# A change to a kernel

A Trainium2 kernel in raw Bass. Each change is traced through the code before it is run; then its result is given, and at the end why.

## The inputs

From the reference program:

~~~python
kernel_name = 'mk_early_fusion_d1_tok_img768_r4_27a20b'
~~~

The reference program's inputs, by name, type and shape:

~~~text
x: float32 [16, 3, 112, 112]
txt: float32 [16, 128, 192]
L0_tok_W: float32 [768, 192]
L0_tok_b: float32 [192]
L0_tok_cls_token: float32 [1, 1, 192]
L0_attn_w_qkv: float32 [576, 192]
L0_attn_b_qkv: float32 [576]
L0_attn_w_out: float32 [192, 192]
L0_attn_b_out: float32 [192]
L0_ffn_router_w: float32 [8, 192]
L0_ffn_probe_w: float32 [24, 192]
L0_ffn_router_emb: float32 [8, 24]
L0_ffn_fatigue: float32 [8]
L0_ffn_energy: float32 [8]
L0_ffn_w_fast1: float32 [8, 192, 768]
L0_ffn_w_slow1: float32 [8, 192, 768]
L0_ffn_h_fast1: float32 [8, 192, 768]
L0_ffn_m_gate1: float32 [8]
L0_ffn_b1: float32 [8, 768]
L0_ffn_w_fast2: float32 [8, 768, 192]
L0_ffn_w_slow2: float32 [8, 768, 192]
L0_ffn_h_fast2: float32 [8, 768, 192]
L0_ffn_m_gate2: float32 [8]
L0_ffn_b2: float32 [8, 192]
~~~

## The kernel

This version passes the check below. Parts that the changes do not touch are left out, as marked.

~~~python
from contextlib import ExitStack
import numpy as np
import concourse.bass as bass
from concourse import mybir
F32 = mybir.dt.float32
F32R = mybir.dt.float32r
I32 = mybir.dt.int32
U32 = mybir.dt.uint32
ALU = mybir.AluOpType
ACT = mybir.ActivationFunctionType
AX = mybir.AxisListType
B = 16
PS = 16
GRID = 7
NPATCH = GRID * GRID
TXT = 128
T = 1 + NPATCH + TXT
HT = T // 2
N = B * T
C = 192
CA, CT = 128, 64
NH, HD = 12, 16
PAIRS = NH // 2
UNITS = 2 * PAIRS
UR = 4
KC = 3 * PS * PS // 128
E, H, TOPK, DR = 8, 768, 2, 24
HC = H // 128
CAP = N + 128
BLOCKS = (TOPK * N + E * 127) // 128
LIST_TILES = -(-N // 128)
ROWS = E * CAP + 8 * 128
WCOLS = 2 * H + HC * C
ROW = C + 2
OW = -(-3 * T // 32) * 32
RC = 2 * E + DR
SCALE = HD ** -0.5
NTOK = B * GRID
K_ID, K_TRI = 0, 128
K_ONE = K_TRI + HT
K_DESC = K_ONE + 128
K_BASE = K_DESC + 4 * E
K_TOK = K_BASE + 4 * E
K_JJ = K_TOK + 4
K_KK = K_JJ + BLOCKS
K_CUM = K_KK + LIST_TILES
K_COLS = K_CUM + E * E
def shape_constants():
    c = np.zeros((128, K_COLS), np.float32)
    c[:, K_ID:K_ID + 128] = np.eye(128)
    c[:HT, K_TRI:K_TRI + HT] = np.triu(np.ones((HT, HT)), 1)
    c[:, K_ONE:K_ONE + 128] = 1
    c[:, K_DESC:K_DESC + 4 * E] = np.tile(E - np.arange(E), 4)
    c[:, K_BASE:K_BASE + 4 * E] = np.tile(CAP * np.arange(E), 4)
    p = np.arange(128)
    for i in range(4):
        c[:, K_TOK + i] = (i // 2) * T + (i % 2) * HT + p
    c[:, K_JJ:K_JJ + BLOCKS] = np.arange(BLOCKS)
    c[:, K_KK:K_KK + LIST_TILES] = 128 * np.arange(LIST_TILES)
    c[:, K_CUM:K_CUM + E * E] = np.tril(np.ones((E, E))).ravel()
    sel = np.zeros((2, PAIRS, 2, T), np.float32)
    sel[0, :, 0], sel[1, :, 1] = 1, 1
    empty = np.zeros((128, ROW), np.float32)
    empty[:, C + 1] = (N + p).astype(np.uint32).view(np.float32)
    return {"shape_consts": c, "head_select": sel, "empty_slots": empty}
def build_program(nc, x, txt, tok_w, tok_b, cls, w_qkv, b_qkv, w_out, b_out, router_w, probe_w, router_emb,
                  fatigue, energy, w_fast1, w_slow1, h_fast1, m_gate1, b1, w_fast2, w_slow2, h_fast2,
                  m_gate2, b2, shape_consts, head_select, empty_slots, out):
    ctx = ExitStack()
    with ctx:
        def sb(name, shape, dt=F32):
            return ctx.enter_context(nc.sbuf_tensor(name, shape, dt))
        def pb(name, shape, dt=F32):
            return ctx.enter_context(nc.psum_tensor(name, shape, dt))
        def sem(name):
            return ctx.enter_context(nc.semaphore(name))
        def sems(name, n):
            return [sem(f"{name}{i}") for i in range(n)]
        h_dram = nc.dram_tensor("h_tokens", [N, C], F32, kind="Internal").ap()
        qk_dram = [nc.dram_tensor(f"qk_split{i}", [2, 3, 2 * HD, PAIRS * T], F32, kind="Internal").ap() for i in range(2)]
        m_dram = [nc.dram_tensor(f"neg_max{i}", [2 * NH, HT], F32, kind="Internal").ap() for i in range(2)]
        emb_dram = nc.dram_tensor("patch_rows", [B * GRID, GRID, C], F32, kind="Internal").ap()
        slots_dram = nc.dram_tensor("slots", [ROWS, ROW], F32, kind="Internal").ap()
        kon = sb("kon", [128, K_COLS])
        ident = kon[:, K_ID:K_ID + 128]
        empty = sb("empty", [128, ROW])
        experts = sb("experts", [128, E, WCOLS])
        stage_s = sb("stage_s", [128, WCOLS])
# ... lines 89 to 125 left out
        osum = sb("osum", [128, OW // 32])
        xn2 = sb("xn2", [HT, 2, 2, C])
        xn2T = sb("xn2T", [128, 2, T])
        rt = sb("rt", [HT, 4, RC])
        rsq = sb("rsq", [HT, 4, DR])
        rss = sb("rss", [HT, 4])
        rnm = sb("rnm", [HT, 4])
        rinv = sb("rinv", [HT, 4])
        lg = sb("lg", [HT, 4, E])
        lg2 = sb("lg2", [HT, 4, E])
        top = sb("top", [HT, 2, 4])
        cand = sb("cand", [HT, 4, E])
        cmx = sb("cmx", [HT, 4])
        hot = sb("hot", [HT, 2, 4, E])
        cum = sb("cum", [HT, 5, E])
        dlt = sb("dlt", [HT, 4])
        edl = sb("edl", [HT, 4])
        gates = sb("gates", [HT, 2, 4])
        rank = sb("rank", [HT, 4, E])
        rsel = sb("rsel", [HT, 2, 4, E])
        rowf = sb("rowf", [HT, 2, 4])
        rowi = sb("rowi", [HT, 2, 4], U32)
        tokf = sb("tokf", [HT, 4])
        slot_rows = sb("slot_rows", [HT, 4, 2, ROW])
        cnt = sb("cnt", [1, E])
        tcmp = sb("tcmp", [1, E, LIST_TILES])
        nblk = sb("nblk", [1, E])
        tcum = sb("tcum", [1, E, E])
        ends = sb("ends", [1, E])
        tge = sb("tge", [1, BLOCKS, E])
        twt = sb("twt", [1, E])
        trow = sb("trow", [1, BLOCKS, E])
        tabf = sb("tabf", [1, 2 * BLOCKS + E])
        tabi = sb("tabi", [1, 2 * BLOCKS + E], I32)
        xs = [sb(f"xs{i}", [128, ROW]) for i in range(4)]
        sxa = [sb(f"sxa{i}", [128, 128]) for i in range(2)]
        sxt = [sb(f"sxt{i}", [CT + 1, 128]) for i in range(2)]
        relu = [stage_s[:, 0:H], stage_s[:, H:2 * H]]
        hid = [stage_h[:, 0:H], stage_h[:, H:2 * H]]
# ... lines 165 to 174 left out
        def p_rank(): return pV[0:HT, 464:464 + 4 * E]
# ... lines 176 to 194 left out
        (nm_floor, nm_inv, align_ok, lin_ok, lg_ok, lg2_ok, cum_cp, cum_ok, rank_ok, den_ok, gate0_ok, gate1_ok, rsel_ok,
         rowf_ok) = (sem(n) for n in ("nm_floor", "nm_inv", "align_ok", "lin_ok", "lg_ok", "lg2_ok", "cum_cp", "cum_ok",
                                      "rank_ok", "den_ok", "gate0_ok", "gate1_ok", "rsel_ok", "rowf_ok"))
        pick_max, pick_eq, pick_order, pick_best, hot_ok = (sems(n, 2) for n in (
            "pick_max", "pick_eq", "pick_order", "pick_best", "hot_ok"))
        (dl_ok, ed_ok, rank_ps, row_ok, sc_done, wprep) = (sem(n) for n in (
            "dl_ok", "ed_ok", "rank_ps", "row_ok", "sc_done", "wprep"))
        slot_cp, settled = sem("slot_cp"), sem("settled")
        cnt_ps, tab_ok, tch, pad_done = (sem(n) for n in ("cnt_ps", "tab_ok", "tch", "pad_done"))
        (sx_ps, sx_ok, u_ps, relu_ok, hid_ok, hT_ps, hT_a, hT_v, y2_ps, ys_ok, yg_ok, add_done) = (
# ... lines 205 to 207 left out
        FIRST, LAST = -1, B + 6
        LOOP0, LOOP1 = 4, 7
        WARM_FILL, WARM_DRAIN = 22, 14
        S0 = 3
        def settle(eng):
            eng.sem_inc(settled, 1)
        def run_steps(eng, step):
            for s in range(FIRST, 2 * LOOP0):
                step(s // 2, s % 2, s)
            with eng.Fori(LOOP0, LOOP1) as t:
                step(t, 0, None)
                step(t, 1, None)
            for s in range(2 * LOOP1, LAST + 1):
                step(s // 2, s % 2, s)
        def batch(q, par, off, s):
            if s is not None and not 0 <= s + off < B:
                return None
            return q + (par + off) // 2, (par + off) % 2
        def n(b, back=0):
            return 2 * b[0] + b[1] + 1 - back
        def un(b, u, back=0):
            return UNITS // UR * (n(b, back) - 1) + u // UR + 1
        def first(b, k=1):
            return isinstance(b[0], int) and 2 * b[0] + b[1] < k
        def expert_loads(dst, wA, wB, e):
            ee = bass.ds(e, 1)
            A = wA[ee].rearrange("a k h -> (a k) h")
            return ((dst[:, 0:H], A[0:CA, :]), (dst[0:CT, H:2 * H], A[CA:C, :]),
                    (dst[:, 2 * H:].rearrange("p (k c) -> p k c", k=HC), wB[ee].rearrange("a (k p) c -> p (a k) c", p=128)))
        def expert(e):
            return experts[:, bass.ds(e, 1), :].rearrange("p a w -> p (a w)")
        xp3 = experts[0:NTOK, 4:6, :].rearrange("p a w -> p (a w)")[:, 0:3 * PS * PS * GRID]
        xq3 = experts[0:NTOK, 6:8, :].rearrange("p a w -> p (a w)")[:, 0:3 * PS * PS * GRID]
# ... lines 241 to 254 left out
        PRE_LO = (2, 4)
        PRE_X = PRE_LO[1] + 2
        PRE_SS = PRE_X + 2
        PRE_EMBN = PRE_SS + 5
        PRE_NT = PRE_EMBN + 1
        PRE_V = PRE_NT + 4
        PRE_STAGE, PRE_T, PRE_G = 11, 5, 3
        def patch_views(c):
            src = xp3[:, c * PS * PS * GRID:(c + 1) * PS * PS * GRID].rearrange("p (i w j) -> p w i j", i=PS, w=GRID)
            return src, xq3.rearrange("p (w c i j) -> p w c i j", w=GRID, c=3, i=PS)[:, :, c]
        block = ctx.enter_context(nc.Block())
        @block.sync
        def _(sp):
# ... lines 268 to 272 left out
            sp.dma_start(hd3[:, 0, :], cls[0].to_broadcast([B, C])).then_inc(s_hd, 16)
            sp.dma_start(hd3[:, 1 + NPATCH:T, :], txt).then_inc(s_hd, 16)
            sp.dma_start(r_in, router_w).then_inc(s_sm, 16)
            sp.dma_start(pr_in, probe_w).then_inc(s_sm, 16)
            sp.dma_start(em_in, router_emb).then_inc(s_sm, 16)
            sp.dma_start(fe_in[:, 0:E], energy.rearrange("(a n) -> a n", a=1).to_broadcast([HT, E])).then_inc(s_sm, 16)
            sp.dma_start(fe_in[:, E:2 * E], fatigue.rearrange("(a n) -> a n", a=1).to_broadcast([HT, E])).then_inc(s_sm, 16)
            sp.dma_start(mg[:, 0, :], m_gate1.rearrange("(a n) -> a n", a=1).to_broadcast([128, E])).then_inc(s_sm, 16)
            sp.dma_start(mg[:, 1, :], m_gate2.rearrange("(a n) -> a n", a=1).to_broadcast([128, E])).then_inc(s_sm, 16)
            sp.dma_start(b2_bc[:], b2.rearrange("(a e) n -> a (e n)", a=1).to_broadcast([128, E * C]).rearrange(
                "p (e n) -> p e n", e=E)).then_inc(s_sm, 16)
            for a in range(2):
                sp.dma_start(bv_bc[:, a, :], b_qkv[2 * C:3 * C].rearrange("(a n) -> a n", a=1).to_broadcast([HT, C])).then_inc(s_sm, 16)
            sp.dma_start(empty[:], empty_slots).then_inc(s_sm, 16)
            sp.wait_ge(s_sm, 16 * small_loads)
            sp.dma_start(slots_dram[E * CAP:, :].rearrange("(k p) c -> p k c", p=128),
                         empty[:].unsqueeze(1).to_broadcast([128, 8, ROW])).then_inc(s_dummy, 16)
            sp.dma_start(out[N:N + 128, :], empty[:, 0:C]).then_inc(s_dummy, 16)
            sp.wait_ge(emb_ok, GRID)
            hdp = hd3[:, 1:1 + NPATCH, :].rearrange("b (h w) c -> b h w c", h=GRID)
            sp.dma_start(emb_dram, emb).then_inc(s_emb_st, 16)
            sp.wait_ge(s_emb_st, 16)
            sp.dma_start(hd3[:, 1:1 + NPATCH, :], emb_dram.rearrange("(b h) w c -> b (h w) c", h=GRID)).then_inc(s_hd, 16)
            sp.wait_ge(s_hd, 48)
            def load_hA(b):
                if not first(b, 2):
                    sp.wait_ge(xn_ok, n(b, 2))
                sp.dma_start(hA[b[1]][:], h_dram[bass.ds((2 * b[0] + b[1]) * T, T), :].rearrange(
                    "(a p) c -> p a c", a=2)).then_inc(hA_in[b[1]], 16)
            def load_fast(e):
                for dst, src in expert_loads(expert(e), w_fast1, w_fast2, e):
                    sp.dma_start(dst, src).then_inc(fast_in, 16)
                sp.dma_start(experts[CT:CT + 1, bass.ds(e, 1), H:2 * H].rearrange("p a w -> p (a w)"),
                             b1[bass.ds(e, 1), :]).then_inc(fast_in, 16)
            def load_slow(e):
                for dst, src in expert_loads(stage_s, w_slow1, w_slow2, e):
                    sp.dma_start(dst, src).then_inc(slow_in, 16)
            def step(q, par, s):
# ... lines 311 to 315 left out
                if bk:
                    if not first(bk, 2):
                        sp.wait_ge(xn2_ok, n(bk, 2))
                        settle(sp)
                        sp.wait_ge(h2_out[bk[1]], 16 * bk[0])
                    sp.dma_start(hR[bk[1]][:], h_dram[bass.ds((2 * bk[0] + bk[1]) * T, T), :].rearrange(
                        "(a p) c -> p a c", a=2)).then_inc(hR_in[bk[1]], 16)
                if r1:
                    sp.wait_ge(h2_ok, n(r1))
                    sp.dma_start(out[bass.ds((2 * r1[0] + r1[1]) * T, T), :].rearrange("(a p) c -> p a c", a=2),
                                 hR[r1[1]][:]).then_inc(h2_out[r1[1]], 16)
                if par == 0 and (s is None or 0 <= s < 2 * E):
# ... lines 328 to 337 left out
                if f:
                    d = qk_dram[f[1]]
                    sp.wait_ge(qk_hi_ok, 3 * n(f))
                    settle(sp)
                    if not first(f, 2):
                        sp.wait_ge(qk_in[f[1]], 64 * f[0])
                        settle(sp)
# ... lines 345 to 348 left out
                        sp.dma_start(d_rows(i, g), qk_rows(qk_hi, i)).then_inc(qk_out[f[1]], 16)
                    sp.wait_ge(qk_lo_ok, 3 * n(f))
                    for i, g in ((0, 1), (1, 2)):
                        sp.dma_start(d_rows(i, g), qk_rows(qk_lo, i)).then_inc(qk_out[f[1]], 16)
                if par == 0 and (s is None or 0 < s < 2 * E):
                    sp.wait_ge(wprep, q)
                    load_slow(q)
            run_steps(sp, step)
            sp.wait_ge(tab_ok, 1)
            for e in range(E):
                row = sp.value_load(tabi[0:1, 2 * BLOCKS + e:2 * BLOCKS + e + 1], min_val=0, max_val=E * CAP)
                sp.dma_start(slots_dram[bass.ds(row, 128), :], empty[:]).then_inc(pad_done, 16)
            sp.wait_ge(pad_done, 16 * E)
            sp.wait_ge(sc_done, 16 * TOPK * 2 * B)
            def load_tile(j, r, guard):
                row = sp.value_load(tabi[0:1, bass.ds(j, 1)], min_val=0, max_val=ROWS - 128)
                if guard:
                    sp.wait_ge(add_done, 16 * (j - 3))
                sp.dma_start(xs[r][:], slots_dram[bass.ds(row, 128), :]).then_inc(xs_in[r], 16)
            for r in range(4):
                load_tile(r, r, False)
            with sp.Fori(1, BLOCKS // 4) as t:
                for r in range(4):
                    load_tile(4 * t + r, r, True)
            for p in range(2):
                sp.wait_ge(h2_out[p], 16 * B // 2)
        @block.tensor
        def _(pe):
            mm = nc.tensor.matmul
            tr = nc.tensor.transpose
            def keep_warm(k, bank=pX):
                for _ in range(k):
                    mm(bank[:, 0:128], ident, ident, start=True, stop=True)
# ... lines 382 to 397 left out
            def transpose_patches(w):
                banks = pS if w % 2 == 0 else (pQ, pR)
                if w > 1:
                    pe.wait_ge(patch_ta, w - 1)
                    pe.wait_ge(patch_tv, w - 1)
                for k in range(KC):
                    c0 = (w * KC + k) * 128
                    last = tr(banks[k // 3][:, (k % 3) * NTOK:(k % 3 + 1) * NTOK], xq3[:, c0:c0 + 128], ident[0:NTOK, 0:NTOK])
                last.then_inc(patch_tr, 1)
# ... lines 407 to 428 left out
            def step(q, par, s):
# ... lines 430 to 461 left out
                for u in range(UNITS):
# ... lines 463 to 525 left out
                    if u == 11 and ranks:
# ... lines 527 to 530 left out
                        mm(p_rank(), kon[0:HT, K_TRI:K_TRI + HT], hot[:, 1, :, :], start=False, stop=False)
                        mm(p_rank(), kon[0:HT, K_ONE:K_ONE + HT], cum[:, 0:4, :], start=False, stop=True).then_inc(rank_ps, 1)
                if bk:
                    values(UNITS - 1)
# ... lines 535 to 571 left out
            pe.wait_ge(h2_ok, B)
            mm(pV[:, 0:E], kon[0:HT, K_ONE:K_ONE + 128], cum[:, 4, :], start=True, stop=True).then_inc(cnt_ps, 1)
            U = [pS, pT]
            def transpose_slots(j, r, t, guard):
                pe.wait_ge(xs_in[r], 16 * t + 16)
                if guard:
                    pe.wait_ge(sx_ok, 2 * j)
                tr(pX[:, 0:128], xs[r][:, 0:CA], ident)
                tr(pX[0:CT, 128:256], xs[r][:, CA:C], ident).then_inc(sx_ps, 1)
            def up(j, par, guard, ew):
                pe.wait_ge(sx_ok, 2 * j + 2)
                if guard:
                    pe.wait_ge(relu_ok, 2 * (j - 1))
                for i, (c0, w) in enumerate(((0, 512), (512, 256))):
                    o = U[i][par][:, 0:w]
                    mm(o, sxa[par][:], experts[:, bass.ds(ew, 1), c0:c0 + w].rearrange("p a w -> p (a w)"), start=True, stop=False)
                    last = mm(o, sxt[par][:], experts[0:CT + 1, bass.ds(ew, 1), H + c0:H + c0 + w].rearrange("p a w -> p (a w)"),
                              start=False, stop=True)
                last.then_inc(u_ps, 1)
            def transpose_hidden(j, par, guard):
                if guard:
                    pe.wait_ge(hT_a, j)
                    pe.wait_ge(hT_v, j)
                for k in range(HC):
                    if k == 0:
                        pe.wait_ge(hid_ok, 2 * j + 1)
                    if k == 4:
                        pe.wait_ge(hid_ok, 2 * j + 2)
                    o = pQ if k < 3 else pR
                    last = tr(o[:, (k % 3) * 128:(k % 3 + 1) * 128], hid[par][:, k * 128:(k + 1) * 128], ident)
                last.then_inc(hT_ps, 1)
            def down(j, guard, ew):
                pe.wait_ge(hT_a, j + 1)
                pe.wait_ge(hT_v, j + 1)
                if guard:
                    pe.wait_ge(ys_ok, j)
                for k in range(HC):
                    last = mm(pV[:, 0:C], hidT[:, k, :],
                              experts[:, bass.ds(ew, 1), 2 * H + k * C:2 * H + (k + 1) * C].rearrange("p a w -> p (a w)"),
                              start=(k == 0), stop=(k == HC - 1))
                last.then_inc(y2_ps, 1)
            def expert_of(j):
                return pe.value_load(tabi[0:1, bass.ds(BLOCKS + j, 1)], min_val=0, max_val=E - 1)
            pe.wait_ge(tab_ok, 1)
            pe.wait_ge(sc_done, 16 * (TOPK * 2 * B - 1))
            keep_warm(WARM_DRAIN)
            transpose_slots(0, 0, 0, False)
            up(0, 0, False, expert_of(0))
            transpose_slots(1, 1, 0, True)
            def ffn(t, r, guard, ahead=2):
                j, par = 4 * t + r, r % 2
                e_next, e = expert_of(j + 1) if ahead else None, expert_of(j)
                transpose_hidden(j, par, guard)
                if ahead:
                    up(j + 1, 1 - par, guard, e_next)
                if ahead > 1:
                    transpose_slots(j + 2, (r + 2) % 4, t + (r + 2) // 4, True)
                down(j, guard, e)
            for r in range(4):
                ffn(0, r, r > 0)
# ... lines 632 to 637 left out
        def _(act):
            sc = nc.scalar
            sc.dma_start(kon[:], shape_consts).then_inc(s_kon, 16)
            for qk in range(2):
                for pp in range(2):
# ... lines 643 to 646 left out
            for qk in range(2):
                for pp in range(2):
                    src = b_qkv[(2 * qk + pp) * 96:(2 * qk + pp + 1) * 96].rearrange("(i x a) -> x i a", i=3, a=1)
                    sc.dma_start(bqk[64 * qk + pp:64 * qk + 64:2].unsqueeze(2), src,
                                 allow_slow_non_contiguous=True).then_inc(s_sm, 16)
            act.wait_ge(s_wq, 16 * 5)
# ... lines 653 to 726 left out
            def tile(j, par, guard):
                act.wait_ge(sx_ps, j + 1)
                if guard:
                    act.wait_ge(u_ps, j - 1)
                sc.copy(sxa[par][:], pX[:, 0:128]).then_inc(sx_ok, 1)
                sc.copy(sxt[par][0:CT, :], pX[0:CT, 128:256]).then_inc(sx_ok, 1)
            def relu_tile(j, par, guard):
                act.wait_ge(u_ps, j + 1)
                if guard:
                    act.wait_ge(hid_ok, 2 * (j - 1))
                sc.activation(relu[par][:, 0:512], pS[par][:], ACT.Relu).then_inc(relu_ok, 1)
                sc.activation(relu[par][:, 512:768], pT[par][:, 0:256], ACT.Relu).then_inc(relu_ok, 1)
            def hidT_half(j, guard):
                act.wait_ge(hT_ps, j + 1)
                if guard:
                    act.wait_ge(y2_ps, j)
                sc.copy(hidT[:, 0:3, :], pQ[:, 0:384].rearrange("p (k t) -> p k t", k=3)).then_inc(hT_a, 1)
# ... lines 744 to 747 left out
            def ffn(t, r, guard, ahead=2):
                j, par = 4 * t + r, r % 2
                hidT_half(j, guard)
                if ahead > 1:
                    tile(j + 2, par, True)
                if ahead:
                    relu_tile(j + 1, 1 - par, guard)
# ... lines 755 to 762 left out
        def _(dve):
            v = nc.vector
            pre = [0]
            def p(ins):
                pre[0] += 1
                ins.then_inc(v_pre, 1)
                return pre[0]
            def pw(ins):
                dve.wait_ge(v_pre, p(ins))
# ... lines 772 to 797 left out
            dve.wait_ge(s_sm, 16 * small_loads)
            pw(v.tensor_tensor(r_sc[:, 24:48], em_in, em_in, ALU.mult))
            pw(v.tensor_reduce(r_sc[:, 0:1], r_sc[:, 24:48], AX.X, ALU.add))
            dve.wait_ge(g_pre, PRE_G)
            pw(v.tensor_scalar(r_sc[:, 2:3], r_sc[:, 1:2], 0.02 / C, 0.02 / C, ALU.mult, ALU.add))
            pw(v.tensor_scalar(r_sc[:, 3:4], r_sc[:, 1:2], 1e-12, None, ALU.max))
            pw(v.reciprocal(r_sc[:, 4:5], r_sc[:, 3:4]))
            pw(v.tensor_scalar(em_in, em_in, r_sc[:, 4:5], 0.02, ALU.mult, ALU.mult))
            pw(v.tensor_scalar(r_in, r_in, r_sc[:, 2:3], None, ALU.add))
            assert pre[0] == PRE_EMBN, pre[0]
            dve.wait_ge(t_pre, 4)
            p(v.tensor_copy(nT_sb, pX[0:DR, 448:448 + E]))
            assert pre[0] == PRE_NT
            pw(v.tensor_scalar(fe_in, fe_in, 0.1, None, ALU.mult))
            pw(v.tensor_tensor(fe_in[:, 0:E], fe_in[:, 0:E], fe_in[:, E:2 * E], ALU.subtract))
            pw(v.tensor_copy(bias_e[:], fe_in[:, 0:E].unsqueeze(1).to_broadcast([HT, 4, E])))
            v.tensor_scalar(bqk[0:64, :], bqk[0:64, :], SCALE, None, ALU.mult)
            v.memset(cum[:, 4, :], 0.0)
            dve.wait_ge(s_kon, 16)
            v.tensor_copy(tokf[:], kon[0:HT, K_TOK:K_TOK + 4])
            v.memset(sxt[0][CT:CT + 1, :], 1.0)
            v.memset(sxt[1][CT:CT + 1, :], 1.0)
            for i in range(2):
                v.memset(vaug[i][:], 1.0)
            v.memset(o_raw, 1.0)
            dve.wait_ge(t_pre, 5)
            v.tensor_copy(wroute[:, 0, :], pV[:, 0:RC])
            pw(v.tensor_copy(wroute[0:CT, 1, :], pV[0:CT, 64:64 + RC]))
            assert pre[0] == PRE_V, pre[0]
            def norm_stats(src, st, st_sem, b, a):
                ins = v.bn_stats(st[b[1]][:, a, :], src[:, a, :])
                if a == 1:
                    ins.then_inc(st_sem, 1)
            def norm_aggregate(st, mv, st_sem, mv_sem, b):
                dve.wait_ge(st_sem, n(b))
                settle(dve)
                v.bn_aggr(mv[b[1]][:, 0, :], st[b[1]][:, 0, :])
                v.bn_aggr(mv[b[1]][:, 1, :], st[b[1]][:, 1, :]).then_inc(mv_sem, 1)
            def step(q, par, s):
                pr, f, g, m, bk, r1 = (batch(q, par, o, s) for o in (1, 0, -1, -2, -3, -4))
                r2 = par == 0 and (s is None or 6 <= s < 6 + B)
# ... lines 839 to 841 left out
                def expert_part(i, e):
                    rows, cols = ((slice(0, 128), slice(0, H)), (slice(0, CT), slice(H, 2 * H)), (slice(0, 128), slice(2 * H, WCOLS)))[i]
                    gate = mg[rows, i // 2, bass.ds(e, 1)]
                    ins = v.scalar_tensor_tensor(expert(e)[rows, cols], stage_s[rows, cols], gate, expert(e)[rows, cols], ALU.mult, ALU.add)
                    if i == 2:
                        ins.then_inc(wprep, 1)
                def route(i):
                    src = lg if i < 10 else lg2
                    c = int(i > 10)
                    if i == 0:
                        dve.wait_ge(rt_pow, 2 * k)
# ... lines 853 to 856 left out
                    if i == 2:
                        dve.wait_ge(nm_inv, k)
                        v.tensor_tensor(lg2[:], rt[:, :, E:2 * E], rnm[:].unsqueeze(2).to_broadcast([HT, 4, E]), ALU.mult).then_inc(align_ok, 1)
                    if i == 3:
                        dve.wait_ge(align_ok, k)
# ... lines 862 to 865 left out
                    if i in (5, 11):
                        dve.wait_ge(lg_ok if i == 5 else lg2_ok, k)
                        v.tensor_reduce(top[:, c, :], src[:], AX.X, ALU.max).then_inc(pick_max[c], 1)
                    if i in (6, 12):
                        dve.wait_ge(pick_max[c], k)
                        v.tensor_tensor(cand[:], src[:], top[:, c, :].unsqueeze(2).to_broadcast([HT, 4, E]), ALU.is_equal).then_inc(pick_eq[c], 1)
                    if i in (7, 13):
                        dve.wait_ge(pick_eq[c], k)
                        v.tensor_tensor(cand[:], cand[:], kon[0:HT, K_DESC:K_DESC + 4 * E].rearrange("p (a e) -> p a e", a=4), ALU.mult).then_inc(pick_order[c], 1)
                    if i in (8, 14):
                        dve.wait_ge(pick_order[c], k)
                        v.tensor_reduce(cmx[:], cand[:], AX.X, ALU.max).then_inc(pick_best[c], 1)
                    if i in (9, 15):
                        dve.wait_ge(pick_best[c], k)
                        v.tensor_tensor(hot[:, c, :, :], cand[:], cmx[:].unsqueeze(2).to_broadcast([HT, 4, E]), ALU.is_equal).then_inc(hot_ok[c], 1)
                    if i == 10:
                        dve.wait_ge(hot_ok[0], k)
                        v.scalar_tensor_tensor(flat(lg2[:]), flat(hot[:, 0, :, :]), -1e30, flat(lg[:]), ALU.mult, ALU.add).then_inc(lg2_ok, 1)
                    if i == 16:
                        v.tensor_tensor(dlt[:], top[:, 1, :], top[:, 0, :], ALU.subtract).then_inc(dl_ok, 1)
                    if i == 17:
                        dve.wait_ge(hot_ok[1], k)
                        v.tensor_tensor(flat(cand[:]), flat(hot[:, 0, :, :]), flat(hot[:, 1, :, :]), ALU.add)
                    if i == 18:
                        v.tensor_copy(cum[:, 0, :], cum[:, 4, :]).then_inc(cum_cp, 1)
                    if 19 <= i < 23:
                        dve.wait_ge(cum_cp if i == 19 else cum_ok, k if i == 19 else 4 * (k - 1) + i - 19)
                        v.tensor_tensor(cum[:, i - 18, :], cum[:, i - 19, :], cand[:, i - 19, :], ALU.add).then_inc(cum_ok, 1)
                def slot_channels(c):
                    if c == 0 and (s is None or k > 1):
                        dve.wait_ge(sc_done, 128 * (k - 1))
                    v.tensor_copy(slot_rows[:, :, c, 0:C], xn2[:].rearrange("p b a c -> p (b a) c")).then_inc(slot_cp, 1)
                if g:
                    dve.wait_ge(v_ps, n(g))
                    if not first(g):
                        dve.wait_ge(va_ok, n(g, 1))
                    v.tensor_tensor(vtmp[:], pV[0:HT, 0:2 * C], bv_bc[:].rearrange("p a c -> p (a c)"), ALU.add).then_inc(v_ok, 1)
                if r2:
                    for i in range(6):
                        route(i)
                if f:
                    dve.wait_ge(xT_hi, n(f))
                    v.tensor_tensor(xa_lo[:], pX[:, 0:T], xa_hi[:].bitcast(F32), ALU.subtract)
                    v.tensor_tensor(xt[CT:128, :], pX[CT:128, T:2 * T], xt[CT:128, :].bitcast(F32), ALU.subtract).then_inc(xT_lo, 1)
                if r2:
                    for i in range(6, 11):
                        route(i)
                for u in range(UNITS):
                    if m:
                        pp, a = u // 2, u % 2
                        dve.wait_ge(s_ps[u % UR], un(m, u))
                        if u == 0 and not first(m):
                            dve.wait_ge(mT_ps, n(m, 1))
                        v.tensor_reduce(mx[:, :, pp, a], pS[u % 2][0:HT, 0:2 * T].rearrange("p (h t) -> p h t", h=2),
                                        AX.X, ALU.max).then_inc(mx_ok[u % UR], 1)
                    if r2:
                        route(11 + u)
# ... lines 923 to 934 left out
                    if 9 <= u < 11 and pr:
                        if u == 9:
                            dve.wait_ge(hA_in[pr[1]], 16 * pr[0] + 16)
                            if not first(pr, 2):
                                dve.wait_ge(ln1_pow, n(pr, 2))
                        norm_stats(hA[pr[1]], st1, ln1_st, pr, u - 9)
                    if u == 11 and pr:
                        norm_aggregate(st1, mv1, ln1_st, ln1_mv, pr)
                    if u == 9 and r1:
                        dve.wait_ge(ln2_pow, n(r1))
                        if not first(r1, 2):
                            dve.wait_ge(x2T_ps, n(r1, 2))
                        if r2:
                            dve.wait_ge(slot_cp, 2 * k)
                        for a in range(2):
                            last = v.tensor_scalar(xn2[:, r1[1], a, :], hR[r1[1]][:, a, :], mv2[r1[1]][:, a, 0:1],
                                                   rs2[r1[1]][:, a, 1:2], ALU.subtract, ALU.mult)
                        last.then_inc(xn2_ok, 1)
                if m:
                    dve.wait_ge(mT_ps, n(m))
                    if not first(m):
                        pm = m[1] ^ 1
                        dve.wait_ge(m_out[pm], 16 * (m[0] - (1 if m[1] == 0 else 0)) + 16)
                    v.tensor_scalar(mT[:], pS[0][0:2 * NH, 0:HT], -1.0, None, ALU.mult).then_inc(mT_ok, 1)
                if pr:
                    dve.wait_ge(ln1_pow, n(pr))
                    if not first(pr):
                        dve.wait_ge(xT_ps, n(pr, 1))
                    for a in range(2):
                        v.tensor_scalar(xn[:, a, 0:C], hA[pr[1]][:, a, :], mv1[pr[1]][:, a, 0:1],
                                        rs1[pr[1]][:, a, 1:2], ALU.subtract, ALU.mult)
                        last = v.tensor_scalar(xn[:, a, C:256], hA[pr[1]][:, a, CA:C], mv1[pr[1]][:, a, 0:1],
                                               rs1[pr[1]][:, a, 1:2], ALU.subtract, ALU.mult)
                    last.then_inc(xn_ok, 1)
                if weights:
# ... lines 970 to 977 left out
                if r1:
# ... lines 979 to 983 left out
                    dve.wait_ge(rt_cp, n(r1))
                    v.tensor_tensor(rsq[:, sl, :], rt[:, sl, 2 * E:], rt[:, sl, 2 * E:], ALU.mult).then_inc(rt_sq, 1)
                    dve.wait_ge(rt_sq, n(r1))
                    if not first(r1, 2):
                        dve.wait_ge(rt_pow, n(r1, 2))
                    v.tensor_reduce(rss[:, sl], rsq[:, sl, :], AX.X, ALU.add).then_inc(rt_ss, 1)
                if r2:
                    dve.wait_ge(rank_ps, k)
                    v.tensor_tensor(rank[:].rearrange("p a e -> p (a e)"), p_rank(), kon[0:HT, K_BASE:K_BASE + 4 * E], ALU.add).then_inc(rank_ok, 1)
                if r2:
                    dve.wait_ge(ed_ok, k)
                    v.tensor_scalar(rinv[:], edl[:], 1.0, None, ALU.add).then_inc(den_ok, 1)
                    dve.wait_ge(rank_ok, k)
                    for c in range(2):
                        last = v.tensor_tensor(rsel[:, c, :, :], hot[:, c, :, :], rank[:], ALU.mult)
                    last.then_inc(rsel_ok, 1)
                    dve.wait_ge(den_ok, k)
                    v.reciprocal(gates[:, 0, :], rinv[:]).then_inc(gate0_ok, 1)
                    dve.wait_ge(rsel_ok, k)
                    v.tensor_reduce(rowf[:].rearrange("p c a -> p (c a)"), rsel[:].rearrange("p c a e -> p (c a) e"), AX.X, ALU.add).then_inc(rowf_ok, 1)
                    dve.wait_ge(gate0_ok, k)
                    v.tensor_tensor(gates[:, 1, :], gates[:, 0, :], edl[:], ALU.mult).then_inc(gate1_ok, 1)
                    dve.wait_ge(rowf_ok, k)
                    dve.wait_ge(gate1_ok, k)
                    if s == B + 4:
                        slot_channels(0)
                        slot_channels(1)
                    v.tensor_copy(rowi[:], rowf[:])
                    for c in range(2):
                        v.tensor_copy(slot_rows[:, :, c, C:C + 1], gates[:, c, :].unsqueeze(2))
                        last = v.tensor_copy(slot_rows[:, :, c, C + 1:C + 2].bitcast(U32), tokf[:].unsqueeze(2))
                    last.then_inc(row_ok, 1)
                    dve.wait_ge(row_ok, k)
                    v.tensor_scalar(tokf[:], tokf[:], float(2 * T), None, ALU.add)
                if bk:
                    dve.wait_ge(o_cp, 2 * n(bk))
                    settle(dve)
                    v.transpose(o_tr, o_raw).then_inc(o_tr_ok, 1)
                    dve.wait_ge(o_tr_ok, n(bk))
                    blocks = o_tr.rearrange("p (b x) -> p b x", x=32)
                    v.reciprocal(osum[:].unsqueeze(2), blocks[:, :, HD:HD + 1]).then_inc(o_rc, 1)
                    dve.wait_ge(o_rc, n(bk))
                    v.tensor_tensor(blocks, blocks, osum[:].unsqueeze(2).to_broadcast([128, OW // 32, 32]), ALU.mult).then_inc(o_mul, 1)
                    dve.wait_ge(o_mul, n(bk))
                    settle(dve)
                    if not first(bk):
                        dve.wait_ge(y_ps, n(bk, 1))
                        settle(dve)
                    v.transpose(o_out, o_tr).then_inc(o_ok, 1)
                if f:
                    for i in range(3):
                        dve.wait_ge(qk_hi_ok, 3 * n(f, 1) + (2 if i < 2 else 3))
                        if i == 0 and not first(f):
                            pf = f[1] ^ 1
                            dve.wait_ge(qk_out[pf], 96 * (f[0] - (1 if f[1] == 0 else 0)) + 96)
# ... lines 1039 to 1043 left out
            def link(ins):
                links[0] += 1
                ins.then_inc(tch, 1)
                dve.wait_ge(tch, links[0])
            dve.wait_ge(cnt_ps, 1)
            link(v.tensor_copy(cnt[:], pV[0:1, 0:E]))
            kk = kon[0:1, K_KK:K_KK + LIST_TILES].unsqueeze(1).to_broadcast([1, E, LIST_TILES])
            link(v.tensor_tensor(tcmp[:], cnt[:].unsqueeze(2).to_broadcast([1, E, LIST_TILES]), kk, ALU.is_gt))
            link(v.tensor_reduce(nblk[:], tcmp[:], AX.X, ALU.add))
            link(v.tensor_tensor(tcum[:], kon[0:1, K_CUM:K_CUM + E * E].rearrange("p (a b) -> p a b", a=E),
                                 nblk[:].unsqueeze(1).to_broadcast([1, E, E]), ALU.mult))
            link(v.tensor_reduce(ends[:], tcum[:], AX.X, ALU.add))
            jj = kon[0:1, K_JJ:K_JJ + BLOCKS]
            link(v.tensor_tensor(tge[:], jj.unsqueeze(2).to_broadcast([1, BLOCKS, E]),
                                 ends[:].unsqueeze(1).to_broadcast([1, BLOCKS, E]), ALU.is_ge))
            link(v.tensor_reduce(tabf[:, BLOCKS:2 * BLOCKS], tge[:], AX.X, ALU.add))
            link(v.tensor_scalar(tabf[:, BLOCKS:2 * BLOCKS], tabf[:, BLOCKS:2 * BLOCKS], float(E - 1), None, ALU.min))
            link(v.tensor_scalar(twt[:], nblk[:], -128.0, float(CAP), ALU.mult, ALU.add))
            link(v.tensor_tensor(trow[:], tge[:], twt[:].unsqueeze(1).to_broadcast([1, BLOCKS, E]), ALU.mult))
            link(v.tensor_reduce(tabf[:, 0:BLOCKS], trow[:], AX.X, ALU.add))
            link(v.scalar_tensor_tensor(tabf[:, 0:BLOCKS], jj, 128.0, tabf[:, 0:BLOCKS], ALU.mult, ALU.add))
            link(v.tensor_tensor(tabf[:, 2 * BLOCKS:], cnt[:], kon[0:1, K_BASE:K_BASE + E], ALU.add))
            v.tensor_copy(tabi[:], tabf[:]).then_inc(tab_ok, 1)
            dve.wait_ge(tab_ok, 1)
            def square(j, par, guard):
                for i, cols in enumerate((slice(0, 512), slice(512, H))):
                    dve.wait_ge(relu_ok, 2 * j + 1 + i)
                    if guard and i == 0:
                        dve.wait_ge(hT_ps, j - 1)
                    r_ = relu[par][:, cols]
                    v.tensor_tensor(hid[par][:, cols], r_, r_, ALU.mult).then_inc(hid_ok, 1)
            def hidT_half(j, guard):
                dve.wait_ge(hT_ps, j + 1)
                if guard:
                    dve.wait_ge(y2_ps, j)
                v.tensor_copy(hidT[:, 3:6, :], pR[:, 0:384].rearrange("p (k t) -> p k t", k=3)).then_inc(hT_v, 1)
            def output(j, r, par, guard, e):
                dve.wait_ge(y2_ps, j + 1)
                v.tensor_tensor(ysum[par], pV[:, 0:C], b2_bc[:, bass.ds(e, 1), :].rearrange("p a c -> p (a c)"),
                                ALU.add).then_inc(ys_ok, 1)
                dve.wait_ge(ys_ok, j + 1)
                if guard:
                    dve.wait_ge(add_done, 16 * (j - 1))
                v.tensor_scalar(ygate[par], ysum[par], xs[r][:, C:C + 1], None, ALU.mult).then_inc(yg_ok, 1)
            def ffn(t, r, guard, ahead=True):
                j, par = 4 * t + r, r % 2
                hidT_half(j, guard)
                if ahead:
                    square(j + 1, 1 - par, guard)
                e = dve.value_load(tabi[0:1, bass.ds(BLOCKS + j, 1)], min_val=0, max_val=E - 1)
                output(j, r, par, guard, e)
            square(0, 0, False)
# ... lines 1096 to 1103 left out
        def _(pool):
# ... lines 1105 to 1112 left out
            g.memset(kdiag[0][:].bitcast(F32), 0.0)
            g.memset(kdiag[1][:].bitcast(F32), 0.0)
            g.memset(powers[:, 0:2], -0.5)
            g.memset(powers[:, 2:4], 0.5).then_inc(g_pre, 1)
            pool.wait_ge(g_pre, 2)
            pool.wait_ge(v_pre, PRE_SS)
            g.tensor_tensor(r_sc[:, 1:2], r_sc[:, 0:1], powers[0:E, 2:3], ALU.pow).then_inc(g_pre, 1)
            def rsqrt(mv, rs, mv_sem, pe_sem, pow_sem, b):
                pool.wait_ge(mv_sem, n(b))
                settle(pool)
                g.tensor_scalar(rs[b[1]][:, :, 0:1], mv[b[1]][:, :, 1:2], 1e-5, None, ALU.add).then_inc(pe_sem, 1)
                pool.wait_ge(pe_sem, n(b))
                g.tensor_tensor(rs[b[1]][:, :, 1], rs[b[1]][:, :, 0], powers[:, 0:2], ALU.pow).then_inc(pow_sem, 1)
            def scatter(k, j):
                a, c = j // 2, j % 2
                if not (isinstance(k, int) and k + j == 0):
                    pool.wait_ge(sc_done, 128 * k + 16 * j)
                settle(pool)
                g.indirect_dma_start(slots_dram, bass.IndirectOffsetOnAxis(ap=rowi[:, c, a:a + 1], axis=0),
                                     slot_rows[:, a, c, :], None).then_inc(sc_done, 16)
            def step(q, par, s):
                pr, gg, m, bk, r1 = (batch(q, par, o, s) for o in (1, -1, -2, -3, -4))
                if par == 0 and (s is None or 8 <= s < B + 4 or s == LAST):
                    scatter(q - 4, 7)
                turn = iter(range(1, 8))
                drain = s is not None and s > B + 2
                def next_scatter():
                    if par == 1 and (s is None or 7 <= s):
                        scatter(q - 3, next(turn))
                def probe_norms():
                    if r1:
                        pool.wait_ge(rt_ss, n(r1))
                        if r1[1] == 0 and not first(r1, 2):
                            pool.wait_ge(nm_inv, r1[0])
                        sl = slice(2 * r1[1], 2 * r1[1] + 2)
                        g.tensor_tensor(rnm[:, sl], rss[:, sl], powers[:, 2:4], ALU.pow).then_inc(rt_pow, 1)
                def add_hebbian(i):
                    if par == 1 and (s is None or 0 <= s < 2 * E):
                        if i == 0:
                            pool.wait_ge(fast_in, 64 * q + 64)
                            settle(pool)
                        dst, src = expert_loads(expert(q), h_fast1, h_fast2, q)[i]
                        pool.dma_start(dst, src, accum_op=ALU.add).then_inc(hebb_in, 16)
# ... lines 1156 to 1160 left out
                if r1:
                    if not first(r1, 2):
                        pool.wait_ge(xn2_ok, n(r1, 2))
                    rsqrt(mv2, rs2, ln2_mv, ln2_pe, ln2_pow, r1)
# ... lines 1165 to 1172 left out
                if pr:
                    if not first(pr, 2):
                        pool.wait_ge(xn_ok, n(pr, 2))
                    rsqrt(mv1, rs1, ln1_mv, ln1_pe, ln1_pow, pr)
# ... lines 1177 to 1204 left out
            run_steps(pool, step)
            pool.wait_ge(sc_done, 16 * 4 * B)
            for p_ in range(2):
                pool.wait_ge(h2_out[p_], 8 * B)
            def add(j, r, guard):
                pool.wait_ge(yg_ok, j + 1)
                if guard:
                    pool.wait_ge(add_done, 16 * j)
                settle(pool)
                g.indirect_dma_start(out, bass.IndirectOffsetOnAxis(ap=xs[r][:, C + 1:C + 2].bitcast(U32), axis=0),
                                     ygate[r % 2], None, compute_op=ALU.add).then_inc(add_done, 16)
# ... lines 1216 to 1221 left out
_INS = ["x", "txt", "L0_tok_W", "L0_tok_b", "L0_tok_cls_token", "L0_attn_w_qkv", "L0_attn_b_qkv", "L0_attn_w_out",
# ... lines 1223 to 1225 left out
def kernel(**inputs):
    import concourse.bacc as bacc
    from concourse.bass_utils import run_bass_kernel_spmd
    nc = bacc.Bacc("TRN2", target_bir_lowering=False, num_devices=1)
    arrays = {f"in_{k}": np.ascontiguousarray(inputs[k]) for k in _INS}
    arrays.update({f"const_{k}": a for k, a in shape_constants().items()})
    args = [nc.dram_tensor(k, a.shape, mybir.dt.from_np(a.dtype), kind="ExternalInput").ap() for k, a in arrays.items()]
    out = nc.dram_tensor("out_rows", [N + 128, C], F32, kind="ExternalOutput").ap()
    build_program(nc, *args, out)
    r = run_bass_kernel_spmd(nc, [arrays], core_ids=[0])
    return r.results[0]["out_rows"][:N].reshape(B, T, C)
~~~

## The check

Each version is built for the chip and then run in the instruction-level simulator with its race detector on. The run must end, and the outputs must be finite and agree with the reference within bounds. A version can fail by a data race, a semaphore race, a deadlock, NaN or inf, wrong values, a read of memory that it has not written, or a refusal by the build. The simulator fills memory that was never written with NaN and refuses most reads of bytes that still belong to an earlier tile.

## Change 1, to the kernel above

~~~diff
--- before.py
+++ after.py
@@ -29,7 +29,9 @@
 CAP = N + 128
 BLOCKS = (TOPK * N + E * 127) // 128
 LIST_TILES = -(-N // 128)
-ROWS = E * CAP + 8 * 128
+SR = 96
+SPARE = E * CAP + 8 * 128
+ROWS = SPARE + 8 * (SR - T // 2)
 WCOLS = 2 * H + HC * C
 ROW = C + 2
 OW = -(-3 * T // 32) * 32
@@ -44,7 +46,9 @@
 K_JJ = K_TOK + 4
 K_KK = K_JJ + BLOCKS
 K_CUM = K_KK + LIST_TILES
-K_COLS = K_CUM + E * E
+K_REAL = K_CUM + E * E
+K_SPARE = K_REAL + 1
+K_COLS = K_SPARE + 8
 def shape_constants():
     c = np.zeros((128, K_COLS), np.float32)
     c[:, K_ID:K_ID + 128] = np.eye(128)
@@ -58,6 +62,9 @@
     c[:, K_JJ:K_JJ + BLOCKS] = np.arange(BLOCKS)
     c[:, K_KK:K_KK + LIST_TILES] = 128 * np.arange(LIST_TILES)
     c[:, K_CUM:K_CUM + E * E] = np.tril(np.ones((E, E))).ravel()
+    c[:HT, K_REAL] = 1
+    for j in range(8):
+        c[HT:SR, K_SPARE + j] = SPARE + j * (SR - HT) + np.arange(SR - HT)
     sel = np.zeros((2, PAIRS, 2, T), np.float32)
     sel[0, :, 0], sel[1, :, 1] = 1, 1
     empty = np.zeros((128, ROW), np.float32)
@@ -143,10 +150,10 @@
         gates = sb("gates", [HT, 2, 4])
         rank = sb("rank", [HT, 4, E])
         rsel = sb("rsel", [HT, 2, 4, E])
-        rowf = sb("rowf", [HT, 2, 4])
-        rowi = sb("rowi", [HT, 2, 4], U32)
+        rowf = sb("rowf", [SR, 2, 4])
+        rowi = sb("rowi", [SR, 2, 4], U32)
         tokf = sb("tokf", [HT, 4])
-        slot_rows = sb("slot_rows", [HT, 4, 2, ROW])
+        slot_rows = sb("slot_rows", [SR, 4, 2, ROW])
         cnt = sb("cnt", [1, E])
         tcmp = sb("tcmp", [1, E, LIST_TILES])
         nblk = sb("nblk", [1, E])
@@ -285,7 +292,7 @@
                 sp.dma_start(bv_bc[:, a, :], b_qkv[2 * C:3 * C].rearrange("(a n) -> a n", a=1).to_broadcast([HT, C])).then_inc(s_sm, 16)
             sp.dma_start(empty[:], empty_slots).then_inc(s_sm, 16)
             sp.wait_ge(s_sm, 16 * small_loads)
-            sp.dma_start(slots_dram[E * CAP:, :].rearrange("(k p) c -> p k c", p=128),
+            sp.dma_start(slots_dram[E * CAP:SPARE, :].rearrange("(k p) c -> p k c", p=128),
                          empty[:].unsqueeze(1).to_broadcast([128, 8, ROW])).then_inc(s_dummy, 16)
             sp.dma_start(out[N:N + 128, :], empty[:, 0:C]).then_inc(s_dummy, 16)
             sp.wait_ge(emb_ok, GRID)
@@ -361,7 +368,7 @@
             sp.wait_ge(pad_done, 16 * E)
             sp.wait_ge(sc_done, 16 * TOPK * 2 * B)
             def load_tile(j, r, guard):
-                row = sp.value_load(tabi[0:1, bass.ds(j, 1)], min_val=0, max_val=ROWS - 128)
+                row = sp.value_load(tabi[0:1, bass.ds(j, 1)], min_val=0, max_val=SPARE - 128)
                 if guard:
                     sp.wait_ge(add_done, 16 * (j - 3))
                 sp.dma_start(xs[r][:], slots_dram[bass.ds(row, 128), :]).then_inc(xs_in[r], 16)
@@ -820,6 +827,8 @@
             for i in range(2):
                 v.memset(vaug[i][:], 1.0)
             v.memset(o_raw, 1.0)
+            v.memset(rowf[:], 0.0)
+            v.memset(slot_rows[:], 0.0)
             dve.wait_ge(t_pre, 5)
             v.tensor_copy(wroute[:, 0, :], pV[:, 0:RC])
             pw(v.tensor_copy(wroute[0:CT, 1, :], pV[0:CT, 64:64 + RC]))
@@ -894,7 +903,7 @@
                 def slot_channels(c):
                     if c == 0 and (s is None or k > 1):
                         dve.wait_ge(sc_done, 128 * (k - 1))
-                    v.tensor_copy(slot_rows[:, :, c, 0:C], xn2[:].rearrange("p b a c -> p (b a) c")).then_inc(slot_cp, 1)
+                    v.tensor_copy(slot_rows[0:HT, :, c, 0:C], xn2[:].rearrange("p b a c -> p (b a) c")).then_inc(slot_cp, 1)
                 if g:
                     dve.wait_ge(v_ps, n(g))
                     if not first(g):
@@ -1000,7 +1009,7 @@
                     dve.wait_ge(den_ok, k)
                     v.reciprocal(gates[:, 0, :], rinv[:]).then_inc(gate0_ok, 1)
                     dve.wait_ge(rsel_ok, k)
-                    v.tensor_reduce(rowf[:].rearrange("p c a -> p (c a)"), rsel[:].rearrange("p c a e -> p (c a) e"), AX.X, ALU.add).then_inc(rowf_ok, 1)
+                    v.tensor_reduce(rowf[0:HT].rearrange("p c a -> p (c a)"), rsel[:].rearrange("p c a e -> p (c a) e"), AX.X, ALU.add).then_inc(rowf_ok, 1)
                     dve.wait_ge(gate0_ok, k)
                     v.tensor_tensor(gates[:, 1, :], gates[:, 0, :], edl[:], ALU.mult).then_inc(gate1_ok, 1)
                     dve.wait_ge(rowf_ok, k)
@@ -1008,10 +1017,11 @@
                     if s == B + 4:
                         slot_channels(0)
                         slot_channels(1)
-                    v.tensor_copy(rowi[:], rowf[:])
+                    v.scalar_tensor_tensor(rowi[:].rearrange("p c a -> p (c a)"), rowf[:].rearrange("p c a -> p (c a)"),
+                                           kon[0:SR, K_REAL:K_REAL + 1], kon[0:SR, K_SPARE:K_SPARE + 8], ALU.mult, ALU.add)
                     for c in range(2):
-                        v.tensor_copy(slot_rows[:, :, c, C:C + 1], gates[:, c, :].unsqueeze(2))
-                        last = v.tensor_copy(slot_rows[:, :, c, C + 1:C + 2].bitcast(U32), tokf[:].unsqueeze(2))
+                        v.tensor_copy(slot_rows[0:HT, :, c, C:C + 1], gates[:, c, :].unsqueeze(2))
+                        last = v.tensor_copy(slot_rows[0:HT, :, c, C + 1:C + 2].bitcast(U32), tokf[:].unsqueeze(2))
                     last.then_inc(row_ok, 1)
                     dve.wait_ge(row_ok, k)
                     v.tensor_scalar(tokf[:], tokf[:], float(2 * T), None, ALU.add)
@@ -1125,8 +1135,6 @@
                 g.tensor_tensor(rs[b[1]][:, :, 1], rs[b[1]][:, :, 0], powers[:, 0:2], ALU.pow).then_inc(pow_sem, 1)
             def scatter(k, j):
                 a, c = j // 2, j % 2
-                if not (isinstance(k, int) and k + j == 0):
-                    pool.wait_ge(sc_done, 128 * k + 16 * j)
                 settle(pool)
                 g.indirect_dma_start(slots_dram, bass.IndirectOffsetOnAxis(ap=rowi[:, c, a:a + 1], axis=0),
                                      slot_rows[:, a, c, :], None).then_inc(sc_done, 16)
~~~

### Trace

1. Hunks in order.
 - Constants: `SR = 96`, `SPARE = E*CAP + 8*128`, and `ROWS` grows by `8*(SR - T//2)`.
 - Columns: `K_REAL` and eight `K_SPARE` columns at the end of `kon`.
 - `shape_constants`: ones in rows 0..HT-1 of `K_REAL`, and spare row numbers in rows HT..95 of `K_SPARE`.
 - SBUF: `rowf`, `rowi`, `slot_rows` go from HT to 96 partitions.
 - sp: the dummy fill ends at `SPARE`, and the `load_tile` bound becomes `SPARE - 128`.
 - DVE prologue: two memsets, of `rowf` and `slot_rows`.
 - DVE: `slot_channels`, the `rowf` reduce, and the gate and token copies are limited to `0:HT`.
 - DVE: the `rowi` copy becomes a `scalar_tensor_tensor`.
 - Pool: `scatter` loses `pool.wait_ge(sc_done, 128 * k + 16 * j)`.

2. Numbers. T = 1+49+128 = 178, HT = 89, N = 2848, CAP = 2976, E*CAP = 23808, SPARE = 24832, and SR-HT = 7, so ROWS = 24888. Spare rows for j = 0..7 are 24832+7j .. 24832+7j+6, and the last is 24887, inside the tensor. The dummy fill covers 23808..24831, which is 1024 = 8*128 rows, so its rearrange still divides. The `load_tile` bound is 24704, the old ROWS-128. No tile load reaches the spare rows, so nothing reads them unwritten.

3. Does the new `rowi` formula give correct indices? For p < 89 it is rowf*1 + 0. For p in 89..95 it is 0*0 + spare number, with rowf zero from `v.memset(rowf[:], 0.0)`. All values are below 2^24, so fp32 is exact and the U32 conversion is too. The flat column is c*4+a, and the scatter reads `rowi[:, c, a:a + 1]`, so each of the eight scatters of one pair gets its own seven spare rows. The operands are one [96,8] SBUF tensor, one [96,1] fp32 scalar, one [96,8] SBUF tensor and a [96,8] output, all starting at partition 0. They are legal for the Vector engine and avoid the two-quadrant hang.

4. Are the bytes in partitions 89..95 written before being read? `rowf` and `slot_rows` are set whole by memsets before `pw(v.tensor_copy(wroute[0:CT, 1, :], ...))`, whose completion the DVE waits for. That vector queue is a strict FIFO, and `o_raw` and `cum` are initialised in the same place. `kon` is covered by `dve.wait_ge(s_kon, 16)`. The real rows are ready after `dve.wait_ge(rowf_ok, k)`. Rows 89..95 of `slot_rows` stay zero and go only to spare rows. SBUF growth is nine fp32 columns in `kon`, 36 bytes per partition, since extra partitions cost no bytes along a row.

5. The removed wait. Before, scatter (k, j) waited for `sc_done >= 128k + 16j`, the full completion of every earlier scatter, so one was in flight at a time. What remains in `scatter` is `settle(pool)` and the indirect DMA. `settle` only increments `settled` and waits for nothing. The eight scatters of a pair may now be in flight together. The Trainium skill's DMA page says that DMAs on one queue are not ordered, and that two in flight sharing one semaphore can fill each other's count.

6. Do concurrent scatters touch the same DRAM rows? Real rows are base + rank. The rank comes from `K_TRI` over `hot` and `K_ONE` over `cum`, so an expert's tokens get different ranks. Spare rows differ inside a pair (step 3) but repeat from pair to pair: scatters (0,0) and (1,0) both write 24832..24838. They are separated by the DVE chain `dve.wait_ge(sc_done, 128 * (k - 1))` in `slot_channels`, then the `rowi` write, then `row_ok`. Pool's wait on `row_ok` and the steady calls of `slot_channels` are in lines left out. With k = 2 the wait is for 128, the whole of pair 0. No row conflict is shown.

7. Can that DVE wait be met by the wrong increments? At DVE pair k (counted from 1), scatters of pair k need `row_ok` k, which comes later in the same DVE stream. Only 8(k-1) scatters can exist, so 128(k-1) is their full total. First trip: no wait for k = 1. Middle, k = 4: 384 of 384. Last, k = 8 at s = 20: 896 of 896, before `slot_channels(0)`. Every one of these means all earlier scatters have landed. The same wait protects `rowi` and `slot_rows` from being overwritten while they are read.

8. The other waits on `sc_done`. sp waits for `16 * TOPK * 2 * B` = 1024 and Pool waits for `16 * 4 * B` = 1024. The total is 8 pairs * 8 scatters * 16 = 1024, so both are full totals and stay sound.

9. The tensor engine: `pe.wait_ge(sc_done, 16 * (TOPK * 2 * B - 1))` = 1008, one scatter short of the total. In the old version 1008 meant exactly scatters 0..62, since number 63 was not issued before the count stood at 1008. Now pair 7 starts from 896, and its eight scatters can contribute in any mixture. Any seven of them meet 1008, and so do partial engine increments of all eight.

10. Does something else order the last scatter behind the seven before it? Scatter (7,7) is issued at the start of step 22 by `scatter(q - 4, 7)`, and (7,1) and later in step 21 by `next_scatter`. The next printed Pool wait on `sc_done` is the 1024 after `run_steps`. The DVE does not wait on `sc_done` again after k = 8. Pool lines 1156-1160, 1165-1172 and 1177-1204 are left out, so an unseen wait cannot be excluded, but none is printed. The PE wait can thus be met by different increments.

11. Does that PE wait protect data? After it come `keep_warm` and `transpose_slots`, which waits on `xs_in[r]`. sp loads those tiles only after the 1024 count. The values would therefore be right even if the wait passed early. The fault is in the semaphore's meaning, not in the numbers.

12. Pads against scatters: the pad DMAs start after `tab_ok` and write rows from e*CAP + cnt, above every filled row of that expert. They never touch 24832 and up. More scatters may overlap them in time now, but the bytes are disjoint. `add_done` keeps its own serial wait.

13. Weighing. Indices, spare rows, initialisation and buffer reuse all close. The one printed line that loses its support is the PE wait for 1008 out of 1024, once eight scatters share `sc_done` in flight. The race detector would be expected to report it as a semaphore race in the last pair, with no value changed. The remaining doubt is whether a left-out Pool wait orders the last scatter, or whether the detector tolerates unordered increments of one queue. The forecast is a semaphore race.

Verdict before the run: it fails with a semaphore race (chance of passing: 27 in 100).

### Result

The version failed with a semaphore race.

~~~text
SemaphoreRace: PE (I-3008) waits for semaphore $221 sc_done >= 1008, which can be met by Pool (I-8132) (incremented it to 912), Pool (I-8136) (incremented it to 928), Pool (I-8140) (incremented it to 944), Pool (I-8144) (incremented it to 960), Pool (I-8148) (incremented it to 976), Pool (I-8152) (incremented it to 992), Pool (I-8156) (incremented it to 1008) and also by Pool (I-8136) (incremented it to 928), Pool (I-8140) (incremented it to 944), Pool (I-8144) (incremented it to 960), Pool (I-8148) (incremented it to 976), Pool (I-8152) (incremented it to 992), Pool (I-8156) (incremented it to 1008), Pool (I-8160) (incremented it to 1024): on hardware the wait may pass after either.
~~~

## Trying a fix

Step 9 names it: PE (I-3008) asks `sc_done` for 1008, while Pool's I-8132 to I-8160, the last eight scatters, carry the count from 896 to 1024 unordered. Only the full total is unambiguous; the other printed `sc_done` waits already ask for full totals.

~~~diff
--- before.py
+++ after.py
@@ -621,5 +621,5 @@
                 return pe.value_load(tabi[0:1, bass.ds(BLOCKS + j, 1)], min_val=0, max_val=E - 1)
             pe.wait_ge(tab_ok, 1)
-            pe.wait_ge(sc_done, 16 * (TOPK * 2 * B - 1))
+            pe.wait_ge(sc_done, 16 * TOPK * 2 * B)
             keep_warm(WARM_DRAIN)
             transpose_slots(0, 0, 0, False)
~~~

At 1024 all 64 scatters must have counted, so no subset can meet the PE wait and the eight stay concurrent. No deadlock is expected: the last scatter needs nothing that the tensor engine issues after this wait, and `xs_in` already stood behind 1024. The risk is a second fault that the message hid, such as pads overlapping scatters, but their rows are disjoint. A pass is likely. Chance of passing: 88 in 100.

The patched version passed the check.

The run confirms that the wait for the full 1024 closes the semaphore race in the simulator; the patched version was not run on a chip. That only the full total is unambiguous is too strict: a wait for 896 would also name its increments, since by the chain of step 7 the last eight scatters come after the DVE's wait for 896. The patch cures the fault: all 64 scatters have to count, and the eight scatters of a pair may still be in flight together. It gives up `keep_warm(WARM_DRAIN)` beginning before the last scatter has landed. That the last scatter needs nothing later from the tensor engine rests partly on left-out Pool lines.

## Why change 1 failed

A wait for at least a count is sound when an increment that it did not count comes after the wait, or after the increments that it counted. Before the change, the wait in `scatter` put the last scatter behind the other 63. Without it the last scatter still follows the first 56, through the DVE's wait for 896, but nothing puts its increment after those of the other seven of its pair, or after the PE wait: the Trainium skill's DMA page says that one queue does not make a later DMA wait until an earlier one has finished writing.

By the code only the checker objects, since `transpose_slots` waits on `xs_in[r]`, loaded after the full count. A chip was not run.

The trace in hindsight. Step 9 decided the case, and step 11 rightly found no data behind the early wait.

Steps 6, 7 and 10 rested partly on left-out lines, for Pool's wait on `row_ok`, the steady calls of `slot_channels` and any unseen wait on `sc_done`. The message settles the doubt of step 10: the last scatter is not ordered behind the seven before it. The patched version passes with the same scatters and the same other waits on `sc_done`, which agrees with steps 2 to 8 in the simulator.

To carry over. When a wait that serialised DMAs on one shared semaphore is removed, check every remaining wait on that semaphore, on all engines: each increment that a wait does not count must come after the wait, or after the increments that it counts. The PE wait for 1008 lost that, while the DVE waits for 128 to 896 kept it.
